# A change to a kernel

A Trainium2 kernel in raw Bass. Each change is traced through the code before it is run; then its result is given, and at the end why.

## The inputs

From the reference program:

~~~python
kernel_name = 'mk_conv_seq_d2_conv_nchw192_r2_9e36c9'
~~~

The reference program's inputs, by name, type and shape:

~~~text
x: float32 [8, 96, 64, 64]
L0_conv_plk_filter: float32 [96, 1, 17, 17]
L0_conv_bn1_gamma: float32 [96]
L0_conv_bn1_beta: float32 [96]
L0_conv_bn1_mean: float32 [96]
L0_conv_bn1_var: float32 [96]
L0_conv_pw_weight: float32 [96, 96]
L0_conv_bn2_gamma: float32 [96]
L0_conv_bn2_beta: float32 [96]
L0_conv_bn2_mean: float32 [96]
L0_conv_bn2_var: float32 [96]
L0_conv_se_w1: float32 [32, 96]
L0_conv_se_b1: float32 [32]
L0_conv_se_w2: float32 [96, 32]
L0_conv_se_b2: float32 [96]
L0_conv_gamma: float32 [1]
L1_conv_ln_g: float32 [96]
L1_conv_ln_b: float32 [96]
L1_conv_W_in: float32 [96, 384]
L1_conv_conv_w: float32 [192, 4]
L1_conv_conv_b: float32 [192]
L1_conv_W_xproj: float32 [192, 38]
L1_conv_W_dt: float32 [6, 192]
L1_conv_b_dt: float32 [192]
L1_conv_A_log: float32 [192, 16]
L1_conv_D: float32 [192]
L1_conv_W_out: float32 [192, 96]
~~~

## The kernel

This version passes the check below. Parts that the changes do not touch are left out, as marked.

~~~python
from contextlib import ExitStack
from functools import partial
import concourse.bass as bass
from concourse import mybir
F32 = mybir.dt.float32
BF16 = mybir.dt.bfloat16
ALU = mybir.AluOpType
ACT = mybir.ActivationFunctionType
AX_X = mybir.AxisListType.X
P = 128
B, C, H, W = 8, 96, 64, 64
L = H * W
BN_EPS = 1e-5
LN_EPS = 1e-5
K = 17
PAD = K // 2
XH = W // 2
SHIFTS = PAD + 1
NEAR = PAD // 2
XP = XH + 2 * NEAR
CB = 4
BATCHES = C // CB
FCOLS = SHIFTS * 2
FROWS = 2 * K
YG = 4
NYG = H // YG
DI = 192
HALF = DI // 2
DS = 16
DR = 6
DCONV = 4
T = 1024
SL = 512
NS = L // SL
CHUNKS = L // T
HALO = DCONV - 1
XN = T + 2 * HALO
GC = P // DS
UNITS = DI // GC
HU = UNITS // 2
QN = 32 // GC
ITERS = B * CHUNKS
# ... lines 43 to 47 left out
def wait(eng, sem, count, when=True):
    if when is True or not isinstance(when, (bool, int)) or when:
        eng.wait_ge(sem, count)
def over_slices(eng, *stages):
    most = max(lead for lead, _ in stages)
    def image(b, last=False):
        for s in range(NS):
            for lead, what in stages:
                if s + lead < NS:
                    what(b, s + lead)
                elif not last:
                    what(b + 1, s + lead - NS)
    for s in range(most):
        for lead, what in stages:
            if s >= most - lead:
                what(0, s - (most - lead))
    image(0)
# ... lines 65 to 70 stand in the diff
def load_exp_ln(nc):
    nc.scalar.add_instruction(mybir.InstLoadActFuncSet(name=nc.get_next_instruction_name(), act_func_set_id=EXP_LN, ins=[], outs=[]))
def convolution(nc, d, hs):
    with ExitStack() as ctx:
        def sb(name, shape, dt=F32):
            return ctx.enter_context(nc.sbuf_tensor(name, shape, dt))
        def sem(name):
            return ctx.enter_context(nc.semaphore(name))
# ... lines 79 to 92 left out
        pw = [ctx.enter_context(nc.psum_tensor(f"pw{i}", [P, SL], F32)) for i in range(2)]
# ... lines 94 to 109 left out
        after = [range(NYG // CB * i, NYG // CB * (i + 1)) for i in range(CB)]
# ... lines 111 to 239 left out
def pointwise(nc, d, hs, gate):
    with ExitStack() as ctx:
        def sb(name, shape, dt=F32):
            return ctx.enter_context(nc.sbuf_tensor(name, shape, dt))
        def sem(name):
            return ctx.enter_context(nc.semaphore(name))
        HID = 32
        GROUPS = B * XH // 4
        GPB = GROUPS // B
# ... lines 249 to 259 left out
        sums = sb("sums", [C, GROUPS])
# ... lines 261 to 279 left out
        loads = [(ident[:, :], d["ident"]), (wpw[:, :], d["pw_t"]), (se1[:, :], d["se_w1_t"]), (se2[:, :], d["se_w2_t"]),
                 (b1[:, :], d["se_b1"].unsqueeze(1)), (b2[:, :], d["se_b2"].unsqueeze(1)),
                 (gam[:, :], d["gamma"].partition_broadcast(C))]
# ... lines 283 to 355 left out
def normalise(nc, d, gate):
    RING = 8
    NM = 4
    with ExitStack() as ctx:
        def sb(name, shape, dt=F32):
            return ctx.enter_context(nc.sbuf_tensor(name, shape, dt))
        def sem(name):
            return ctx.enter_context(nc.semaphore(name))
# ... lines 364 to 381 left out
        stored = [sem(f"ln_stored{i}") for i in range(RING)]
# ... lines 383 to 402 left out
                def load(b, s):
                    r = s % RING
                    after(sp, added, NS * b + s - RING + 1)
                    sp.dma_start(h_in[:, r, :], d["act_scr"][b, :, s * SL:(s + 1) * SL]).then_inc(loaded[r], 16)
                    sp.dma_start(x_in[:, r, :], d["x_tok"][b, :, s * SL:(s + 1) * SL]).then_inc(loaded[r], 16)
# ... lines 408 to 416 left out
                def add(b, s):
                    r = s % RING
                    dve.wait_ge(loaded[r], 32 * (NS // RING * b + s // RING + 1))
                    after(dve, mean_ready, NS * b + s - RING + 1)
                    nc.vector.scalar_tensor_tensor(x1[:, r, :], h_in[:, r, :], gate[:, bass.ds(b, 1)], x_in[:, r, :],
                                                   ALU.mult, ALU.add).then_inc(added, 1)
# ... lines 423 to 462 left out
                def store(b, s):
                    act.wait_ge(affine, NS * b + s + 1)
                    act.dma_start(xn[b, :, HALO + s * SL:HALO + (s + 1) * SL], xo[:, s % RING, :]).then_inc(stored[s % RING], 16)
# ... lines 466 to 475 left out
def tap_rows():
    pieces = []
    for tap in range(DCONV):
        lo = 0
        while lo < C:
# ... lines 481 to 483 left out
            lo = hi
# ... lines 485 to 487 left out
def weights(nc, d, w):
    with ExitStack() as ctx:
        def sb(name, shape, dt=F32):
            return ctx.enter_context(nc.sbuf_tensor(name, shape, dt))
        def sem(name):
            return ctx.enter_context(nc.semaphore(name))
# ... lines 494 to 499 stand in the diff
        a_log = sb("a_log", [P, QN, UNITS])
        ident = sb("ident_w", [P, DI])
        w_loaded = sem("w_loaded")
# ... lines 503 to 505 left out
        loads = []
        for tap, lo, hi, j, at in tap_rows():
            rows = slice(at, at + hi - lo)
            loads.append((w_in[rows, j, :], d["w_in"][lo:hi, 0:DI]))
            loads.append((taps[rows, j, :], d["conv_taps"][tap * DI:(tap + 1) * DI].partition_broadcast(hi - lo)))
# ... lines 511 to 519 stand in the diff
        for k in range(QN):
            rows = slice(32 * k, 32 * k + 32)
            loads.append((w["gather"][rows, :], d["gather"].rearrange("(g s) n -> g s n", s=DS)[:, 0:4, 32 * k:32 * k + 32]))
            for q in range(QN):
                loads.append((a_log[rows, q, :], d["a_log"].rearrange("(g s) n -> g s n", s=DS)[:, 4 * q:4 * q + 4, :]))
        with nc.Block() as block:
            @block.sync
            def _(sp):
                for dst, src in loads[0::2]:
                    sp.dma_start(dst, src).then_inc(w_loaded, 16)
            @block.scalar
            def _(act):
                for dst, src in loads[1::2]:
                    act.dma_start(dst, src).then_inc(w_loaded, 16)
                act.wait_ge(w_loaded, 16 * len(loads))
                for k in range(QN):
                    rows = slice(32 * k, 32 * k + 32)
                    nc.scalar.activation(w["a"][rows, :].rearrange("p (m q) -> p q m", q=QN),
                                         a_log[rows, :, :].rearrange("p q (m k) -> p q m k", k=QN)[:, :, :, k], ACT.Exp).then_inc(a_exp, 1)
                act.wait_ge(a_exp, QN)
# ... lines 540 to 545 stand in the diff
                for q in range(QN):
                    nc.vector.tensor_copy(w["spread"][:, q, :].rearrange("p (c s) -> p c s", s=4),
# ... lines 548 to 553 stand in the diff
                        rows = slice(at, at + hi - lo)
                        last = nc.vector.tensor_copy(to[rows, col:col + 1], vectors[rows, k, col, h:h + 1])
                last.then_inc(skip_ready, 1)
                dve.wait_ge(skip_ready, 1)
                nc.vector.tensor_scalar(w["skip"][:, 0:P], ident[:, 0:P], skip[:, 0:1], None, ALU.mult)
                nc.vector.tensor_scalar(w["skip"][:, P:DI], ident[:, P:DI], skip[:, 1:2], None, ALU.mult)
def scan(nc, d, w):
    with ExitStack() as ctx:
        def sb(name, shape, dt=F32):
            return ctx.enter_context(nc.sbuf_tensor(name, shape, dt))
        def sem(name):
            return ctx.enter_context(nc.semaphore(name))
# ... lines 566 to 571 left out
        NDA, NSLOT, NHR, NHC = 4, 3, 4, 6
# ... lines 573 to 582 left out
        ends = sb("ends", [P, 3, UNITS])
# ... lines 584 to 586 left out
        low = sb("low", [P, SL])
        y_sb = sb("y_sb", [P, SL])
        soft = sb("soft", [P, T + SL])
# ... lines 590 to 595 stand in the diff
        zeroed = sem("zeroed")
        b_spread = sem("b_spread")
        decay_ready = sem("decay_ready")
# ... lines 599 to 602 left out
        carried = sem("carried")
# ... lines 604 to 606 left out
        y_stored = sem("y_stored")
        xn_in = sem("xn_in")
        prep_done = sem("prep_done")
        prep_out = sem("prep_out")
# ... lines 611 to 620 left out
        b_in = {q: sem(f"b_in{q}") for q in POOL_QUADS}
        dt_stored = pair("dt_stored")
# ... lines 623 to 628 stand in the diff
        PART = (slice(0, SL), slice(SL, T), slice(T, T + SL))
        HALVES = (slice(0, T), slice(T, T + SL))
# ... lines 631 to 637 stand in the diff
        XN_AT = 2
        BC_AT, B_RAW_AT, B_SPLIT_STORE_AT, STACK_AT = 4, 7, 12, 15
        B_AT = tuple(11 + i for i in range(len(POOL_QUADS)))
        C_AT = (16, 18, 20, 22)
        DT_STORE_AT = (7, 13)
# ... lines 643 to 648 stand in the diff
        def by_dve(n):
            return sum(1 for m in range(n) if m not in BY_POOL)
# ... lines 651 to 661 left out
        def earlier(lag, u, n, it, dr):
            if isinstance(u, int) and u < lag:
# ... lines 664 to 666 left out
            return u - lag, n - lag + UNITS, it - (1 - dr), 1 - dr
        def later(lead, u, n, it, dr):
# ... lines 669 to 685 stand in the diff
                        n = m + LEAD
                        where = (n, it, dr) if n < UNITS else (n - UNITS, it + dr, 1 - dr)
                        for kind, what in tasks:
                            if kind == "front":
                                what(UNITS * p + n, *where)
# ... lines 691 to 702 stand in the diff
                def ready(*counts):
                    return [c if isinstance(c, int) else sp.snap(sp.to_reg(c)) for c in counts]
                def tokens(it, dr):
                    return it % CHUNKS * T if dr == 0 else it % CHUNKS * -T + (CHUNKS - 1) * T
                def rows_by_four(scr, g):
                    return scr[g, :, :, :].rearrange("c b t -> c (b t)").unsqueeze(1).broadcast_to([32, 4, 2 * T])
                def load_dt(u, n, it, dr):
                    pn = 2 * it + dr
                    stored, free = ready(16 * 4 * (pn + 1), u - 8)
# ... lines 712 to 718 left out
                def load_u(u, n, it, dr):
# ... lines 720 to 726 left out
                    if n == 16:
                        sp.wait_ge(u_stored[1], stored)
                    wait(sp, drive_ready, dve_free, not first)
                    wait(sp, pool_drive, pool_free, not first)
                    r, _ = place(n, dr)
                    sp.dma_start(u_rep[r][:, :, :].rearrange("p b t -> p (b t)"), rows_by_four(d["u_scr"][dr], n // 8)).then_inc(u_in[r], 16)
                def front(u, n, it, dr):
                    if isinstance(u, int) and u == 0:
                        load_dt(0, 0, it, dr)
                        load_u(0, 0, it, dr)
                    if n % 8 == 0:
# ... lines 738 to 752 stand in the diff
                        sp.wait_ge(prep_out, out)
                        for s in range(2):
                            sp.dma_start(bc[:, s * SL:(s + 1) * SL], low[64 * s + 32:64 * s + 64, :]).then_inc(bc_stored, 16)
                    if m == B_RAW_AT:
                        stored, free = ready(32 * (pn + 1), 16 * pn)
                        sp.wait_ge(bc_stored, stored)
                        wait(sp, b_split_stored, free, pn)
                        sp.dma_start(b3[:, 0, :], bc[0:DS, :].rearrange("s (g c) -> (s g) c", c=P)).then_inc(b_raw_in, 16)
                    if m == B_SPLIT_STORE_AT:
                        made, = ready(2 * (pn + 1))
# ... lines 763 to 780 left out
                    for h in range(2):
# ... lines 782 to 792 left out
                        if m == U_STORE_AT[h]:
# ... lines 794 to 797 left out
                            for j in range(4):
# ... lines 799 to 801 left out
                                else:
                                    steps = slice(j // 2 * SL, j // 2 * SL + SL)
                                    sp.dma_start(d["u_scr"][dr][2, :, j % 2, steps], u_sb[rows, T:]).then_inc(u_stored[h], 16)
                def back(m, p, it, dr):
                    if m in Y_STORE_AT:
                        g = Y_STORE_AT.index(m)
                        made, = ready(NG * p + g + 1)
                        sp.wait_ge(y_ready, made)
                        for b in range(2):
                            for i in range(2):
                                at = 32 * (2 * b + i)
# ... lines 813 to 821 stand in the diff
                for q in range(QN):
                    sp.wait_ge(c_in[q], 16 * (LAST + 1))
                for q in POOL_QUADS:
                    sp.wait_ge(b_in[q], 16 * (LAST + 1))
                for h in range(2):
                    sp.wait_ge(dt_stored[h], 16 * 4 * (LAST + 1))
                    sp.wait_ge(u_stored[h], 16 * 4 * (LAST + 1))
# ... lines 829 to 834 left out
            def _(pe):
# ... lines 836 to 849 left out
                def back(m, p, it, dr):
# ... lines 851 to 865 left out
                    if m % 8 == SKIP_AT:
                        for b in range(2):
                            for i in range(2):
                                at = 32 * (2 * b + i)
                                if g < 2:
                                    rows, cols, steps = slice(0, P), slice(64 * g + 32 * b, 64 * g + 32 * b + 32), PART[i]
# ... lines 872 to 878 stand in the diff
                        j = CONV_AT[g].index(m)
                        if j == 0:
# ... lines 881 to 886 stand in the diff
                            for s in range(2):
                                mm = nc.tensor.matmul(prep_ps[64 * s:64 * s + 64, :], w["conv"][:, j, P:DI], xn[:, j, PART[s]],
# ... lines 889 to 898 stand in the diff
                            rows = slice(64 * s, 64 * s + 64)
                            mm = nc.tensor.matmul(prep_ps[rows, :], w["low"][rows, 1, :], xa[dr][rows, PART[2]], start=False, stop=True)
                        mm.then_inc(prep_done, 1)
                    if m in DT_AT:
                        g = DT_AT.index(m)
                        pe.wait_ge(prep_out, NPREP * pn + 4 + g)
                        if g < 2:
                            rows = slice(64 * g, 64 * g + DR)
                            mm = nc.tensor.matmul(prep_ps[:, :], w["dt"][rows, 0:P], low[rows, :], start=True, stop=True)
                        else:
                            for s in range(2):
# ... lines 910 to 916 stand in the diff
                    g, q, b = group(n)
                    by_pool_here = n in BY_POOL
                    places = NSLOT if by_pool_here else NDA
                    wait(act, scanned, u - places + 1, not isinstance(u, int) or u >= places)
                    if n == CARRY_AT:
                        act.wait_ge(kept, u - CARRY_AT)
                    r, loads = place(n, dr)
                    if n % 8 == 0:
                        act.wait_ge(dt_in[r], 16 * (NG * it + loads))
                    col = (2 * g + b) * QN + q
                    to = u_ps[n % NSLOT] if by_pool_here else decay[by_dve(n) % NDA]
                    nc.scalar.activation(to[:, :], dt_rep[r][:, b, :], ACT.Exp, scale=w["a"][:, col:col + 1]).then_inc(decay_ready, 1)
                    if n == CARRY_AT:
                        _, _, itv, drv = earlier(CARRY_AT + 1, u, n, it, dr)
                        at = drv * UNITS + (itv % CHUNKS) // (CHUNKS - 1) * ((2 - drv) * UNITS)
                        nc.scalar.copy(carry[:, drv, :], ends[:, :, :].rearrange("p d n -> p (d n)")[:, bass.ds(at, UNITS)]).then_inc(carried, 1)
# ... lines 933 to 955 stand in the diff
                        wait(act, bc_stored, 32 * pn, pn)
                        nc.scalar.copy(low[:, :], prep_ps[:, :]).then_inc(prep_out, 1)
                    if m in DT_AT:
                        g = DT_AT.index(m)
                        h = g // 2
                        if g != 1:
                            wait(act, u_ready, 2 * (pn - 1) + h + 1, pn)
                            wait(act, dt_stored[h], 64 * pn, pn)
                        act.wait_ge(prep_done, NPREP * pn + 5 + g)
                        nc.scalar.activation(soft[:, PART[g]], prep_ps[:, :], ACT.Abs, bias=w["dt_b"][:, h:h + 1])
                        nc.scalar.activation(dt_sb[:, PART[g]], prep_ps[:, :], ACT.Relu, bias=w["dt_b"][:, h:h + 1]).then_inc(prep_out, 1)
                        if g >= 1:
                            act.wait_ge(prep_out, NPREP * pn + 5 + g)
                            nc.scalar.activation(soft[:, HALVES[h]], soft[:, HALVES[h]], ACT.Exp, scale=-1.0).then_inc(soft_step, 1)
                            act.wait_ge(soft_step, 2 * (2 * pn + h) + 1)
                            nc.scalar.activation(soft[:, HALVES[h]], soft[:, HALVES[h]], ACT.Ln, bias=1.0).then_inc(soft_step, 1)
                def back(n, p, it, dr):
                    if n == 0 or n % 8:
                        return
                    g = n // 8 - 1
# ... lines 976 to 984 stand in the diff
                nc.vector.memset(carry[:, :, :], 0.0).then_inc(summed, NHC)
                nc.vector.memset(ends[:, 2, :], 0.0).then_inc(zeroed, 1)
                dve.wait_ge(zeroed, 1)
                def drive(v, nv, itv, drv):
# ... lines 989 to 992 left out
                    r, loads = place(nv, drv)
                    if nv % 8 == 0:
                        dve.wait_ge(u_in[r], 16 * (NG * itv + loads))
                    dve.wait_ge(b_spread, drives(nv, 2 * itv + drv))
                    nc.vector.tensor_tensor(slot[:, :], slot[:, :], u_rep[r][:, b, :], ALU.mult).then_inc(drive_ready, 1)
                def scan_unit(v, nv, itv, drv):
                    dve.wait_ge(decay_ready, v + 1)
# ... lines 1000 to 1006 stand in the diff
                        dve.wait_ge(pool_drive, pool_drives(nv, 2 * itv + drv))
                        factor, term = slot, drive_p[by_pool(nv) % 2]
                    else:
                        dve.wait_ge(drive_ready, drives(nv, 2 * itv + drv))
                        factor, term = decay[by_dve(nv) % NDA], slot
                    nc.vector.tensor_tensor_scan(hring[nv % NHR][:, ::step], factor[:, ::step], term[:, ::step],
                                                 carry[:, drv, nv:nv + 1], ALU.mult, ALU.add).then_inc(scanned, 1)
                def front(u, n, it, dr):
                    if (was := earlier(DRIVE_LAG, u, n, it, dr)) is not None:
# ... lines 1016 to 1022 stand in the diff
                    if nv not in BY_POOL:
                        return
                    g, q, b = group(nv)
                    r, loads = place(nv, drv)
                    k = by_pool(nv)
                    pool.wait_ge(u_in[r], 16 * (NG * itv + loads))
                    pool.wait_ge(b_in[q], 16 * (2 * itv + drv + 1))
                    was = BY_POOL[k - 2] if k >= 2 else BY_POOL[k - 2] - UNITS
                    wait(pool, scanned, v - (nv - was) + 1, not isinstance(v, int) or v >= nv - was)
                    nc.gpsimd.tensor_tensor(drive_p[k % 2][:, :], u_rep[r][:, b, :], b_rep[q][:, :], ALU.mult).then_inc(pool_drive, 1)
                def front(u, n, it, dr):
# ... lines 1034 to 1036 left out
                    v, nv, itv, drv = was
                    q = group(nv)[1]
                    if nv < 8 and nv % 2 == 0:
                        pool.wait_ge(c_in[q], 16 * (2 * itv + drv + 1))
                    pool.wait_ge(scanned, v + 1)
# ... lines 1042 to 1048 stand in the diff
                            nc.gpsimd.tensor_tensor(dt_sb[:, HALVES[h]], soft[:, HALVES[h]], dt_sb[:, HALVES[h]], ALU.add).then_inc(dt_ready, 1)
                        if m == U_AT[h]:
                            pool.wait_ge(dt_ready, 2 * pn + h + 1)
                            pool.wait_ge(silu_done, pn + 1)
                            wait(pool, u_stored[h], 64 * pn, pn)
                            nc.gpsimd.tensor_tensor(u_sb[:, HALVES[h]], dt_sb[:, HALVES[h]], xa[dr][:, HALVES[h]], ALU.mult).then_inc(u_ready, 1)
                    if m == BSPLIT_AT:
                        pool.wait_ge(b_raw_in, 16 * (pn + 1))
                        nc.gpsimd.tensor_tensor(b3[:, 1, :], b3[:, 0, :], upper(b3[:, 0, :]), ALU.subtract).then_inc(b_split, 1)
                        pool.wait_ge(b_split, 2 * pn + 1)
                        nc.gpsimd.tensor_tensor(b3[:, 2, :], b3[:, 1, :], upper(b3[:, 1, :]), ALU.subtract).then_inc(b_split, 1)
                run(pool, ("front", front), ("prep", prep))
# ... lines 1061 to 1069 stand in the diff
        w_out = sb("w_out", [HALF, 2, C])
        yf = sb("yf", [HALF, R, 2, SL])
        yb = sb("yb", [HALF, R, 2, SL])
        xz = sb("xz", [C, R, SL])
        ys = sb("ys", [HALF, R, 2, SL])
        sz = sb("sz", [HALF, R, 2, SL])
        yg = sb("yg", [HALF, R, 2, SL])
        res = sb("res", [C, R, SL])
# ... lines 1078 to 1080 left out
        o_loaded = [sem(f"o_loaded{i}") for i in range(R)]
        o_stored = [sem(f"o_stored{i}") for i in range(R)]
        y_sum = sem("y_sum")
        z_made = sem("z_made")
        z_silu = sem("z_silu")
        gated = sem("gated")
        projected = sem("projected")
        res_ready = sem("res_ready")
        with nc.Block() as block:
            @block.sync
# ... lines 1091 to 1157 stand in the diff
    return {n: ctx.enter_context(nc.sbuf_tensor("w_" + n, s, t)) for n, (s, t) in shapes.items()}
def vision_mixer_kernel(nc, d):
    d["act_scr"] = nc.dram_tensor("act_scr", [B, C, L], F32, kind="Internal").ap()
    d["xn_scr"] = nc.dram_tensor("xn_scr", [B, C, L + 2 * HALO], F32, kind="Internal").ap()
    d["y_scr"] = [nc.dram_tensor(f"y_scr{i}", [B, DI, L], F32, kind="Internal").ap() for i in range(2)]
    d["dt_scr"] = [nc.dram_tensor(f"dt_scr{i}", [DI // 64, 32, 2, T], F32, kind="Internal").ap() for i in range(2)]
# ... lines 1164 to 1166 left out
    with nc.sbuf_tensor("gate", [C, B], F32) as gate:
        with nc.sbuf_tensor("hs", [P, C * B * XH], F32) as hs:
# ... lines 1169 to 1184 left out
    cols = np.empty((2, K, C, SHIFTS, 2), np.float32)
# ... lines 1186 to 1243 left out
~~~

## The check

Each version is built for the chip and then run in the instruction-level simulator with its race detector on. The run must end, and the outputs must be finite and agree with the reference within bounds. A version can fail by a data race, a semaphore race, a deadlock, NaN or inf, wrong values, a read of memory that it has not written, or a refusal by the build. The simulator fills memory that was never written with NaN and refuses most reads of bytes that still belong to an earlier tile. The race detector takes semaphore waits and drains, with what follows from them, as order. Queue order serves between TensorE's matmuls and transposes, except in the row-tile case below; on another engine it does not order a compute instruction's write after an earlier compute instruction's read, whatever the distance. It also counts as data races, when nothing orders them, two engines on one PSUM bank and 32-partition quadrant, reads included; two matmuls from different row tiles of one tiling mode into one bank and quadrant; and two Pool instructions in which different Q7 cores both read or both write the same 16 partitions, the cores being counted from each operand's start partition. A wait on an engine's compute instruction covers its earlier compute instructions. Most reads of SBUF or PSUM bytes last written under another tensor's name are refused, padding included.

## Change 1, to the kernel above

~~~diff
--- before.py
+++ after.py
@@ -65,6 +65,12 @@
     with eng.Fori(1, B - 1) as b:
         image(b)
     image(B - 1, last=True)
+def over_last(eng, *stages):
+    most = max(lead for lead, _ in stages)
+    for s in range(-most, NS):
+        for lead, what in stages:
+            if 0 <= s + lead < NS:
+                what(s + lead)
 def after(eng, sem, count):
     if not isinstance(count, int) or count > 0:
         eng.wait_ge(sem, count)
@@ -494,6 +500,7 @@
         w_in = sb("w_in", [P, 3, DI])
         taps = sb("taps", [P, 3, DI])
         wx = sb("wx", [P, 2, DR + 2 * DS])
+        out_w = sb("out_w", [P, 2, C])
         states = sb("states", [3 * DS, DS])
         vectors = sb("vectors", [P, 3, 2, 2])
         skip = sb("skip", [P, 2])
@@ -511,9 +518,11 @@
         for col, at, h, lo, hi in channel_rows():
             rows = slice(at, at + hi - lo)
             loads.append((wx[rows, col, :], d["w_x"][lo:hi, h, :]))
+            loads.append((out_w[rows, col, :], d["w_out"][lo:hi, h, :]))
             for k, name in enumerate(("conv_b", "dt_b", "skip")):
                 loads.append((vectors[rows, k, col, :], d[name][lo:hi, :]))
         loads += [(w["dt"][64 * s:64 * s + DR, :], d["w_dt"]) for s in range(2)]
+        loads.append((w["z"][:, :], d["w_in"][:, DI:2 * DI]))
         loads.append((ident[:, 0:P], d["ident"]))
         loads += [(ident[64 * s:64 * s + 64, P:DI], d["ident"][0:64, 0:64]) for s in range(2)]
         loads += [(states[i * DS:(i + 1) * DS, :], d["ident"][0:DS, 0:DS]) for i in range(3)]
@@ -540,6 +549,7 @@
                 nc.scalar.mul(w["a"][:, :], w["a"][:, :], -1.0)
             @block.vector
             def _(dve):
+                nc.vector.memset(w["out"][:, 1:3, :], 0.0)
                 nc.vector.memset(w["low"][:, :, :], 0.0).then_inc(low_zero, 1)
                 dve.wait_ge(w_loaded, 16 * len(loads))
                 nc.vector.tensor_tensor(w["conv"][:, :, :], w_in[:, :, :], taps[:, :, :], ALU.mult)
@@ -548,6 +558,9 @@
                                           states[:, 4 * q:4 * q + 4].unsqueeze(1).broadcast_to([3 * DS, 32, 4]))
                 dve.wait_ge(low_zero, 1)
                 nc.vector.tensor_copy(w["low"][:, :, 0:DR], wx[:, :, 0:DR])
+                nc.vector.tensor_copy(w["out"][:, 0, :], out_w[:, 0, :])
+                for s in range(2):
+                    nc.vector.tensor_copy(w["out"][64 * s:64 * s + 64, 1 + s, :], out_w[64 * s:64 * s + 64, 1, :])
                 nc.vector.tensor_copy(w["low"][:, :, 32:64], wx[:, :, DR:])
                 for k, to in enumerate((w["conv_b"], w["dt_b"], skip)):
                     for col, at, h, lo, hi in channel_rows():
@@ -590,6 +603,11 @@
         dt_sb = sb("dt_sb", [P, T + SL])
         u_sb = sb("u_sb", [P, T + SL])
         b3 = sb("b3", [P, 3, P])
+        y_fwd = sb("y_fwd", [P, SL + SL // 2])
+        y_bwd = sb("y_bwd", [P, SL + SL // 2])
+        z_sb = sb("z_sb", [P, SL + SL // 2])
+        xz = sb("xz", [C, SL])
+        res = sb("res", [C, SL])
         u_ps = [ctx.enter_context(nc.psum_tensor(f"u_ps{i}", [P, 2 * SL], F32)) for i in range(NSLOT)]
         y_ps = ctx.enter_context(nc.psum_tensor("y_ps", [P, SL], F32))
         prep_ps = ctx.enter_context(nc.psum_tensor("prep_ps", [P, SL], F32))
@@ -623,6 +641,15 @@
         u_stored = pair("u_stored")
         dt_in = pair("dt_in")
         u_in = pair("u_in")
+        slice_in = sem("slice_in")
+        z_made = sem("z_made")
+        z_out = sem("z_out")
+        z_silu = sem("z_silu")
+        y_sum = sem("y_sum")
+        gated = sem("gated")
+        projected = sem("projected")
+        res_ready = sem("res_ready")
+        out_stored = sem("out_stored")
         CARRY_AT = 10
         SKIP_AT = 3
         NPREP = 7
@@ -631,7 +658,7 @@
         SILU_AT = 0
         LOW_AT = 2
         DT_AT = (4, 5, 6)
-        CONV_AT = ((8, 9, 10), (12, 13, 14), (16, 17, 18))
+        CONV_AT = ((9, 10, 11), (13, 14, 15), (17, 18, 19))
         SUM_AT = (6, 11)
         U_AT = (8, 13)
         BSPLIT_AT = 10
@@ -643,6 +670,9 @@
         U_STORE_AT = (9, 15)
         TAP_ROWS = tap_rows()
         NG = UNITS // 8
+        SLICE_AT, Z_AT = 14, (21, 22)
+        SUM_Y_AT, GATE_AT, PROJECT_AT, RES_AT, OUT_STORE_AT = 1, 3, 7, 8, 10
+        SLICE_DMAS = 7
         Y_STORE_AT = tuple(8 * (g + 1) + 2 if g < NG - 1 else UNITS for g in range(NG))
         NPD = len(BY_POOL)
         NDD = UNITS - NPD
@@ -669,17 +699,20 @@
             if n + lead < UNITS:
                 return u + lead, n + lead, it, dr
             return u + lead, n + lead - UNITS, it + dr, 1 - dr
+        OUT_LAG = 2 * CHUNKS
+        def slice_of(it):
+            return it // CHUNKS - 1, (it + 1) % CHUNKS * T
         def run(eng, *tasks):
             for kind, pn in (("conv", 0), ("prep", 0), ("conv", 1)):
                 for m in range(UNITS):
                     for has, what in tasks:
                         if has == kind:
-                            what(m, pn, 0, pn)
+                            what(m, pn, 0, pn, False)
             for n in range(LEAD):
                 for kind, what in tasks:
                     if kind == "front":
                         what(n, n, 0, 0)
-            with eng.Fori(0, ITERS) as it:
+            def iteration(it, gates, slices):
                 for dr in range(2):
                     p = 2 * it + dr
                     for m in range(UNITS):
@@ -691,12 +724,21 @@
                             elif kind == "back":
                                 what(m, p, it, dr)
                             elif kind == "prep":
-                                what(m, p + 1, it + dr, 1 - dr)
-                            else:
-                                what(m, p + 2, it + 1, dr)
+                                what(m, p + 1, it + dr, 1 - dr, slices[dr])
+                            elif kind == "conv":
+                                what(m, p + 2, it + 1, dr, slices[dr])
+                            elif kind == "gate" and gates[dr]:
+                                what(m, p + 1 - OUT_LAG, it + dr, 1 - dr)
+                            elif kind == "slice" and slices[dr]:
+                                what(m, p - OUT_LAG, it, dr)
                     for kind, what in tasks:
                         if kind == "back":
                             what(UNITS, p, it, dr)
+            with eng.Fori(0, CHUNKS - 1) as it:
+                iteration(it, (False, False), (False, False))
+            iteration(CHUNKS - 1, (False, True), (False, False))
+            with eng.Fori(CHUNKS, ITERS) as it:
+                iteration(it, (True, True), (True, True))
         with nc.Block() as block:
             @block.sync
             def _(sp):
@@ -738,15 +780,15 @@
                         load_dt(*later(8, u, n, it, dr))
                     if n % 8 == 2:
                         load_u(*later(6, u, n, it, dr))
-                def conv(m, pn, it, dr):
+                def conv(m, pn, it, dr, slicing):
                     if m == XN_AT:
                         it = it if isinstance(it, int) else it % ITERS
                         wait(sp, prep_done, NPREP * (pn - 1) + 3, not isinstance(pn, int) or pn > 0)
                         for tap, lo, hi, j, at in TAP_ROWS:
                             first = tokens(it, dr) + (tap if dr == 0 else 2 * HALO - tap)
                             sp.dma_start(xn[at:at + hi - lo, j, :], d["xn_scr"][it // CHUNKS, lo:hi, bass.ds(first, T)]).then_inc(xn_in, 16)
-                def prep(m, pn, it, dr):
-                    first = isinstance(pn, int)
+                def prep(m, pn, it, dr, slicing):
+                    first = isinstance(pn, int) and pn == 0
                     bc = d["bc_scr"][dr]
                     if m == BC_AT:
                         out, = ready(NPREP * pn + 4)
@@ -813,9 +855,30 @@
                                 row = 32 * (2 * g + b)
                                 sp.dma_start(d["y_scr"][dr][it // CHUNKS, row:row + 32, bass.ds(tokens(it, dr) + i * SL, SL)],
                                              y_sb[at:at + 32, :]).then_inc(y_stored, 16)
-                run(sp, ("front", front), ("prep", prep), ("conv", conv), ("back", back))
+                def gate(m, k, it, dr):
+                    if m == SLICE_AT:
+                        image, at = slice_of(it)
+                        at = at + dr * SL
+                        made, free, stored = ready(2 * k, k, 64 * NG * (k + OUT_LAG - 1))
+                        wait(sp, z_made, made, k)
+                        wait(sp, projected, free, k)
+                        sp.wait_ge(y_stored, stored)
+                        sp.dma_start(xz[:, :], d["xn_scr"][image, :, bass.ds(at + HALO, SL)]).then_inc(slice_in, 16)
+                        for to, scr in ((y_fwd, d["y_scr"][0]), (y_bwd, d["y_scr"][1])):
+                            sp.dma_start(to[:, 0:SL], scr[image, 0:P, bass.ds(at, SL)]).then_inc(slice_in, 16)
+                            for s in range(2):
+                                sp.dma_start(to[64 * s:64 * s + 64, SL:], scr[image, P:DI, bass.ds(at + s * (SL // 2), SL // 2)]).then_inc(slice_in, 16)
+                def slice_out(m, k, it, dr):
+                    if m == OUT_STORE_AT:
+                        image, at = slice_of(it)
+                        made, = ready(k + 1)
+                        sp.wait_ge(res_ready, made)
+                        sp.dma_start(d["out"][image, :, bass.ds(at + dr * SL, SL)], res[:, :]).then_inc(out_stored, 16)
+                run(sp, ("front", front), ("prep", prep), ("conv", conv), ("back", back), ("gate", gate), ("slice", slice_out))
                 LAST = 2 * ITERS
                 sp.wait_ge(y_stored, 16 * 4 * NG * LAST)
+                sp.wait_ge(slice_in, 16 * SLICE_DMAS * (LAST - OUT_LAG + 1))
+                sp.wait_ge(out_stored, 16 * (LAST - OUT_LAG))
                 sp.wait_ge(xn_in, 96 * (LAST + 2))
                 sp.wait_ge(b_raw_in, 16 * (LAST + 1))
                 sp.wait_ge(stack_in[0], 16 * (ITERS + 1))
@@ -872,7 +935,7 @@
                                 else:
                                     rows, cols, steps = slice(64 * i, 64 * i + 64), slice(P + 32 * b, P + 32 * b + 32), PART[2]
                                 nc.tensor.matmul(y_ps[at:at + 32, :], w["skip"][rows, cols], xa[dr][rows, steps], start=False, stop=False)
-                def conv(m, pn, it, dr):
+                def conv(m, pn, it, dr, slicing):
                     for g in range(3):
                         if m not in CONV_AT[g]:
                             continue
@@ -881,6 +944,8 @@
                             if g == 0:
                                 pe.wait_ge(xn_in, 96 * (pn + 1))
                             wait(pe, prep_out, NPREP * pn + g, not isinstance(pn, int) or pn + g > 0)
+                            if g == 0 and slicing:
+                                pe.wait_ge(res_ready, pn - 1 - OUT_LAG)
                         if g < 2:
                             mm = nc.tensor.matmul(prep_ps[:, :], w["conv"][:, j, 0:P], xn[:, j, PART[g]], start=(j == 0), stop=(j == 2))
                         else:
@@ -889,10 +954,12 @@
                                                       start=(j == 0), stop=(j == 2))
                         if j == 2:
                             mm.then_inc(prep_done, 1)
-                def prep(m, pn, it, dr):
+                def prep(m, pn, it, dr, slicing):
                     if m == LOW_AT:
                         pe.wait_ge(silu_done, pn + 1)
                         pe.wait_ge(prep_out, NPREP * pn + 3)
+                        if slicing:
+                            pe.wait_ge(z_out, 2 * (pn - OUT_LAG))
                         for s in range(2):
                             nc.tensor.matmul(prep_ps[64 * s:64 * s + 64, :], w["low"][:, 0, :], xa[dr][:, PART[s]], start=True, stop=False)
                         for s in range(2):
@@ -910,7 +977,27 @@
                                 rows = slice(64 * s, 64 * s + DR)
                                 mm = nc.tensor.matmul(prep_ps[64 * s:64 * s + 64, :], w["dt"][rows, P:DI], low[rows, :], start=True, stop=True)
                         mm.then_inc(prep_done, 1)
-                run(pe, ("front", front), ("back", back), ("prep", prep), ("conv", conv))
+                def gate(m, k, it, dr):
+                    if m == Z_AT[0]:
+                        pe.wait_ge(slice_in, 16 * SLICE_DMAS * (k + 1))
+                        pe.wait_ge(prep_out, NPREP * (k + OUT_LAG + 1) + 3)
+                        nc.tensor.matmul(prep_ps[:, :], w["z"][:, 0:P], xz[:, :], start=True, stop=True).then_inc(z_made, 1)
+                    if m == Z_AT[1]:
+                        pe.wait_ge(z_out, 2 * k + 1)
+                        for s in range(2):
+                            mm = nc.tensor.matmul(prep_ps[64 * s:64 * s + 64, 0:SL // 2], w["z"][:, P:DI], xz[:, s * (SL // 2):(s + 1) * (SL // 2)],
+                                                  start=True, stop=True)
+                        mm.then_inc(z_made, 1)
+                def slice_out(m, k, it, dr):
+                    if m == PROJECT_AT:
+                        pe.wait_ge(gated, k + 1)
+                        pe.wait_ge(prep_out, NPREP * (k + OUT_LAG + 2))
+                        for s in range(2):
+                            cols = slice(s * (SL // 2), (s + 1) * (SL // 2))
+                            nc.tensor.matmul(prep_ps[0:C, cols], w["out"][:, 0, :], y_bwd[:, cols], start=True, stop=False)
+                            mm = nc.tensor.matmul(prep_ps[0:C, cols], w["out"][:, 1 + s, :], y_bwd[:, SL:], start=False, stop=True)
+                        mm.then_inc(projected, 1)
+                run(pe, ("front", front), ("back", back), ("prep", prep), ("slice", slice_out), ("conv", conv), ("gate", gate))
             @block.scalar
             def _(act):
                 def front(u, n, it, dr):
@@ -933,23 +1020,26 @@
                     if (was := earlier(NDA, u, n, it, dr)) is not None:
                         v, nv, itv, drv = was
                         if nv == 0:
-                            wait(act, carried, 2 * itv + drv, not isinstance(v, int))
+                            wait(act, carried, 2 * itv + drv, not isinstance(v, int) or v >= UNITS)
                         end = T - 1 if drv == 0 else 0
                         act.wait_ge(scanned, v + 1)
                         nc.scalar.copy(ends[:, drv, nv:nv + 1], hring[nv % NHR][:, end:end + 1]).then_inc(kept, 1)
-                def conv(m, pn, it, dr):
+                def conv(m, pn, it, dr, slicing):
                     for g in range(3):
                         if m == CONV_AT[g][-1]:
                             wait(act, silu_done, pn, pn)
                             act.wait_ge(prep_done, NPREP * pn + g + 1)
                             nc.scalar.activation(xc[:, PART[g]], prep_ps[:, :], ACT.Identity,
                                                  bias=w["conv_b"][:, g // 2:g // 2 + 1]).then_inc(prep_out, 1)
-                def prep(m, pn, it, dr):
+                def prep(m, pn, it, dr, slicing):
                     if m == SILU_AT:
                         wait(act, y_ready, NG * (pn - 1), pn)
                         wait(act, u_ready, 2 * (pn - 1), pn)
                         act.wait_ge(prep_out, NPREP * pn + 3)
                         nc.scalar.activation(xa[dr][:, :], xc[:, :], ACT.Silu).then_inc(silu_done, 1)
+                        if slicing:
+                            act.wait_ge(z_out, 2 * (pn - OUT_LAG))
+                            nc.scalar.activation(z_sb[:, :], z_sb[:, :], ACT.Silu).then_inc(z_silu, 1)
                         load_exp_ln(nc)
                     if m == LOW_AT:
                         act.wait_ge(prep_done, NPREP * pn + 4)
@@ -976,9 +1066,22 @@
                     act.wait_ge(summed, NHC + UNITS * p + n)
                     act.wait_ge(y_stored, 64 * (NG * p + g))
                     nc.scalar.copy(y_sb[:, :], y_ps[:, :]).then_inc(y_ready, 1)
+                def gate(m, k, it, dr):
+                    if m == Z_AT[0]:
+                        wait(act, gated, k, k)
+                        act.wait_ge(z_made, 2 * k + 1)
+                        nc.scalar.copy(z_sb[:, 0:SL], prep_ps[:, :]).then_inc(z_out, 1)
+                    if m == Z_AT[1]:
+                        act.wait_ge(z_made, 2 * k + 2)
+                        nc.scalar.copy(z_sb[:, SL:], prep_ps[:, 0:SL // 2]).then_inc(z_out, 1)
+                def slice_out(m, k, it, dr):
+                    if m == RES_AT:
+                        act.wait_ge(projected, k + 1)
+                        wait(act, out_stored, 16 * k, k)
+                        nc.scalar.copy(res[:, :], prep_ps[0:C, :]).then_inc(res_ready, 1)
                 act.wait_ge(zeroed, 1)
                 load_exp_ln(nc)
-                run(act, ("back", back), ("front", front), ("prep", prep), ("conv", conv))
+                run(act, ("back", back), ("front", front), ("prep", prep), ("slice", slice_out), ("conv", conv), ("gate", gate))
             @block.vector
             def _(dve):
                 nc.vector.memset(ends[:, 0:2, :], 0.0).then_inc(carried, 1)
@@ -1000,7 +1103,7 @@
                     wait(dve, c_applied, v - NHR + 1, not isinstance(v, int) or v >= NHR)
                     wait(dve, kept, v - NHR + 1, not isinstance(v, int) or v >= NHR)
                     if nv == 0:
-                        wait(dve, carried, 2 * itv + drv, not isinstance(v, int))
+                        wait(dve, carried, 2 * itv + drv, not isinstance(v, int) or v >= UNITS)
                     step = 1 if drv == 0 else -1
                     slot = u_ps[nv % NSLOT]
                     if nv in BY_POOL:
@@ -1016,7 +1119,15 @@
                         drive(*was)
                     if (was := earlier(SCAN_LAG, u, n, it, dr)) is not None:
                         scan_unit(*was)
-                run(dve, ("front", front))
+                def slice_out(m, k, it, dr):
+                    if m == SUM_Y_AT:
+                        dve.wait_ge(slice_in, 16 * SLICE_DMAS * (k + 1))
+                        nc.vector.tensor_tensor(y_fwd[:, :], y_fwd[:, :], y_bwd[:, :], ALU.add).then_inc(y_sum, 1)
+                    if m == GATE_AT:
+                        dve.wait_ge(y_sum, k + 1)
+                        dve.wait_ge(z_silu, k + 1)
+                        nc.vector.tensor_tensor(y_bwd[:, :], y_fwd[:, :], z_sb[:, :], ALU.mult).then_inc(gated, 1)
+                run(dve, ("front", front), ("slice", slice_out))
             @block.gpsimd
             def _(pool):
                 def drive(v, nv, itv, drv):
@@ -1042,7 +1153,7 @@
                     pool.wait_ge(summed, v + 1)
                     nc.gpsimd.tensor_tensor(hc[nv % NHC][:, :], hring[nv % NHR][:, :], c_rep[q][:, :],
                                             ALU.mult).then_inc(c_applied, 1)
-                def prep(m, pn, it, dr):
+                def prep(m, pn, it, dr, slicing):
                     for h in range(2):
                         if m == SUM_AT[h]:
                             pool.wait_ge(soft_step, 2 * (2 * pn + h) + 2)
@@ -1061,9 +1172,9 @@
 def output(nc, d):
     with ExitStack() as ctx:
         def sb(name, shape, dt=F32):
-            return ctx.enter_context(nc.sbuf_tensor(name, shape, dt))
+            return ctx.enter_context(nc.sbuf_tensor("last_" + name, shape, dt))
         def sem(name):
-            return ctx.enter_context(nc.semaphore(name))
+            return ctx.enter_context(nc.semaphore("last_" + name))
         R = 4
         NO = 4
         w_z = sb("w_z", [C, DI])
@@ -1091,67 +1202,67 @@
             def _(sp):
                 sp.dma_start(w_z[:, :], d["w_in"][:, DI:2 * DI]).then_inc(o_weights, 16)
                 sp.dma_start(w_out[:, :, :], d["w_out"]).then_inc(o_weights, 16)
-                def load(b, s):
+                def load(s):
                     r = s % R
-                    after(sp, y_sum, NS * b + s - R + 1)
-                    after(sp, z_made, NS * b + s - R + 1)
+                    after(sp, y_sum, s - R + 1)
+                    after(sp, z_made, s - R + 1)
                     sl = slice(s * SL, (s + 1) * SL)
                     for t, src in ((yf, d["y_scr"][0]), (yb, d["y_scr"][1])):
-                        sp.dma_start(t[:, r, :, :], src[b, :, sl].rearrange("(h c) t -> c h t", h=2)).then_inc(o_loaded[r], 16)
-                    sp.dma_start(xz[:, r, :], d["xn_scr"][b, :, HALO + s * SL:HALO + (s + 1) * SL]).then_inc(o_loaded[r], 16)
-                over_slices(sp, (0, load))
+                        sp.dma_start(t[:, r, :, :], src[B - 1, :, sl].rearrange("(h c) t -> c h t", h=2)).then_inc(o_loaded[r], 16)
+                    sp.dma_start(xz[:, r, :], d["xn_scr"][B - 1, :, HALO + s * SL:HALO + (s + 1) * SL]).then_inc(o_loaded[r], 16)
+                over_last(sp, (0, load))
                 for r in range(R):
-                    sp.wait_ge(o_stored[r], 16 * (B * NS // R))
+                    sp.wait_ge(o_stored[r], 16 * (NS // R))
             @block.gpsimd
             def _(pool):
-                def add(b, s):
+                def add(s):
                     r = s % R
-                    pool.wait_ge(o_loaded[r], 48 * (NS // R * b + s // R + 1))
-                    after(pool, gated, NS * b + s - R + 1)
+                    pool.wait_ge(o_loaded[r], 48 * (s // R + 1))
+                    after(pool, gated, s - R + 1)
                     nc.gpsimd.tensor_tensor(ys[:, r, :, :], yf[:, r, :, :], yb[:, r, :, :], ALU.add).then_inc(y_sum, 1)
-                over_slices(pool, (0, add))
+                over_last(pool, (0, add))
             @block.tensor
             def _(pe):
                 pe.wait_ge(o_weights, 32)
-                def make_z(b, s):
-                    pe.wait_ge(o_loaded[s % R], 48 * (NS // R * b + s // R + 1))
-                    after(pe, z_silu, NS * b + s - 1)
+                def make_z(s):
+                    pe.wait_ge(o_loaded[s % R], 48 * (s // R + 1))
+                    after(pe, z_silu, s - 1)
                     for h in range(2):
                         last = nc.tensor.matmul(pz[s % 2][0:HALF, h * SL:(h + 1) * SL], w_z[:, h * HALF:(h + 1) * HALF],
                                                 xz[:, s % R, :], start=True, stop=True)
                     last.then_inc(z_made, 1)
-                def project(b, s):
-                    pe.wait_ge(gated, NS * b + s + 1)
-                    after(pe, res_ready, NS * b + s - NO + 1)
+                def project(s):
+                    pe.wait_ge(gated, s + 1)
+                    after(pe, res_ready, s - NO + 1)
                     for h in range(2):
                         last = nc.tensor.matmul(po[s % NO][0:C, :], w_out[:, h, :], yg[:, s % R, h, :], start=(h == 0), stop=(h == 1))
                     last.then_inc(projected, 1)
-                over_slices(pe, (2, make_z), (0, project))
+                over_last(pe, (2, make_z), (0, project))
             @block.scalar
             def _(act):
-                def gate(b, s):
-                    act.wait_ge(z_made, NS * b + s + 1)
-                    after(act, gated, NS * b + s - R + 1)
+                def gate(s):
+                    act.wait_ge(z_made, s + 1)
+                    after(act, gated, s - R + 1)
                     nc.scalar.activation(sz[:, s % R, :, :].rearrange("p h t -> p (h t)"), pz[s % 2][0:HALF, :], ACT.Silu).then_inc(z_silu, 1)
-                def store(b, s):
+                def store(s):
                     r = s % R
-                    act.wait_ge(projected, NS * b + s + 1)
-                    after(act, o_stored[r], 16 * (NS // R * b + s // R))
+                    act.wait_ge(projected, s + 1)
+                    after(act, o_stored[r], 16 * (s // R))
                     nc.scalar.copy(res[:, r, :], po[s % NO][0:C, :]).then_inc(res_ready, 1)
-                    act.wait_ge(res_ready, NS * b + s + 1)
-                    act.dma_start(d["out"][b, :, s * SL:(s + 1) * SL], res[:, r, :]).then_inc(o_stored[r], 16)
-                over_slices(act, (3, gate), (0, store))
+                    act.wait_ge(res_ready, s + 1)
+                    act.dma_start(d["out"][B - 1, :, s * SL:(s + 1) * SL], res[:, r, :]).then_inc(o_stored[r], 16)
+                over_last(act, (3, gate), (0, store))
             @block.vector
             def _(dve):
-                def multiply(b, s):
+                def multiply(s):
                     r = s % R
-                    dve.wait_ge(y_sum, NS * b + s + 1)
-                    dve.wait_ge(z_silu, NS * b + s + 1)
-                    after(dve, projected, NS * b + s - R + 1)
+                    dve.wait_ge(y_sum, s + 1)
+                    dve.wait_ge(z_silu, s + 1)
+                    after(dve, projected, s - R + 1)
                     nc.vector.tensor_tensor(yg[:, r, :, :], ys[:, r, :, :], sz[:, r, :, :], ALU.mult).then_inc(gated, 1)
-                over_slices(dve, (0, multiply))
+                over_last(dve, (0, multiply))
 def mixer_weights(nc, ctx):
-    shapes = {"conv": ([P, 3, DI], F32), "low": ([P, 2, 64], F32), "dt": ([64 + DR, DI], F32),
+    shapes = {"conv": ([P, 3, DI], F32), "z": ([C, DI], F32), "out": ([P, 3, C], F32), "low": ([P, 2, 64], F32), "dt": ([64 + DR, DI], F32),
               "a": ([P, UNITS], F32),
               "spread": ([3 * DS, QN, P], BF16), "gather": ([P, 32], F32),
               "conv_b": ([P, 2], F32), "dt_b": ([P, 2], F32), "skip": ([P, DI], F32)}
~~~

### Trace

1. Hunks in order.
   - `over_last` is added, for slices of one image.
   - `weights`: `out_w`, loads for `out_w` and `w["z"]`, a memset and copies into `w["out"]`.
   - `scan` gains `y_fwd`, `y_bwd`, `z_sb`, `xz`, `res`, and nine semaphores.
   - CONV_AT moves one slot later; new slots Z_AT (21, 22), PROJECT_AT 7 and others.
   - `run` splits into Fori 0..2, a static iteration 3, and Fori 4..31, with gate and slice tasks.
   - SP, PE, ACT and DVE get gate/slice code; `prep_ps` is shared with z and the projection.
   - The `carried` waits and `first` in SP's `prep` handle static integers.
   - `output` handles only image B-1, under the prefix `last_`; `mixer_weights` gains "z" and "out".

2. Weights. The memset of `w["out"][:, 1:3, :]` precedes the `low` memset, which increments `low_zero`. `dve.wait_ge(low_zero, 1)` stands before the copies and covers the earlier memset, so the overwrite is ordered. Plane 1+s holds 64 rows of weights and 64 zero rows, plane 0 all 128 channels. `out_w` follows the same `channel_rows()` pieces as `vectors`, whose two columns fill `[P, 2]` biases. That helper's body is left out. All loads add to `w_loaded`, and its wait uses `16 * len(loads)`, so the new DMAs are counted.

3. Which slice goes where? UNITS is 24, CHUNKS 4, OUT_LAG 8. The first gate is p=7 (it=3, dr=1): k=0, it argument 4, dr 0. `slice_of(4)` gives image 0, token 1024. Forward chunk 1 is pass 2 and backward chunk 1 is pass 5. SP waits `64 * NG * 7` on `y_stored`, which is passes 0..6, so both exist. At it=7 the slice is chunk 0; its backward part is pass 7, and the k=6 gate waits for passes 0..12. The next image starts at k=8, p=15: chunk 1 of image 1, forward pass 10, backward pass 13, waited through pass 14. The last gate is p=63, k=56, image 7, chunk 1, which is in range. It is loaded but not projected; stored k runs 0..55, images 0..6. `output` does image 7. The final wait of 57 loads matches LAST - OUT_LAG + 1.

4. Can `y_stored` be filled by a later pass? ACT waits `64 * (NG * p + g)` before overwriting `y_sb`, and SP stores only after `y_ready`. Group g+1's increments therefore follow full completion of group g. The count names definite passes.

5. `slice_in`: one `xz` DMA plus two times three makes 7, equal to SLICE_DMAS. Load k waits `z_made` 2k, so `xz` has been read by both z halves, and `projected` k, which follows `gated` and so the reads of `y_fwd` and `y_bwd`. No increments for k+1 can arrive before the consumers of k pass.

6. `prep_ps`, middle pass p=20. `prep` has pn=21: low, then three dt outputs, ending at prep_out 154. PROJECT, k=12, waits `NPREP * (12 + 8 + 2)` = 154. ACT copies at m=8 after `projected` 13. The conv for pn=22 at m=9 waits `res_ready` 22-1-8 = 13. Its three outputs reach 157. Z at m=21, k=13, waits 7*22+3 = 157. The second z waits `z_out` 27, after ACT's first copy. In pass 21 LOW has pn=22 and waits `z_out` 2*14 = 28, both copies. Each PE writer therefore waits for the preceding ACT reader of this bank and quadrant. `prep_done` receives no increments from the new matmuls, so the waits 7*pn+g+1 remain valid.

7. First trips of that chain: the k=0 z is made in pass 7, and `slices` is true from pass 8, whose LOW waits `z_out` 2 and whose conv waits `res_ready` 1. Pass 7 itself projects nothing and its conv needs no such wait.

8. PSUM flags. The projection's s=0 group starts and stops before s=1 starts. The second start clears bits of the bank, not data, as the Trainium skill's PSUM page says, so columns 0:256 keep their finished sums. The accumulating matmul then finds set bits in its own columns. The two z matmuls of 64 output rows occupy different quadrants. K=96 and K=128 start at partition 0, and the operands agree: s=0 takes rows 0..63 with tokens 0..255, and s=1 the other rows and tokens.

9. SBUF hazards on the new buffers. ACT's Silu on `z_sb` waits both `z_out` copies; DVE waits `z_silu`; the next copy waits `gated` k. DVE's product waits `y_sum`, which orders both its read of the sum and the overwrite of `y_bwd`. `res` is rewritten after `out_stored` 16k. Silu comes before `load_exp_ln`, so the later Exp and Ln get their set back.

10. Could the new waits form a cycle? DVE m=3 waits ACT m=0; PE m=7 waits DVE m=3 and ACT m=6; ACT m=8 waits PE m=7; SP m=10 waits ACT m=8. SP's load at m=14 serves DVE m=1 of the next pass. PE z at 21 waits ACT 19, and ACT 21 and 22 follow PE. All go forward in slot order. The front tasks run LEAD ahead; LEAD and the lags are left out. ACT's front needs DVE scans only two or three units back, which DVE reaches before blocking at m=3 unless SCAN_LAG is large.

11. The static iteration 3 supplies integers, for example v=168. The old tests `not isinstance(v, int)` would skip a real `carried` wait; both now add `or v >= UNITS`. SP's `first` now needs pn == 0. Other printed tests have forms such as `or u >= places`, `or v >= NHR` or `or v >= nv - was`. The definition of `first` in `load_u` is left out, so its behaviour with integers cannot be closed here.

12. `output`: `o_loaded` 48*(s//R+1), `o_stored` 16*(NS//R) = 32, and ring waits with b dropped. `over_last` runs s from -most and skips slices out of range. PE leads by 2, ACT by 3. `make_z(s)` waits `z_silu` s-1, which ACT has given without waiting for a later projection. The prefix avoids "w_z" and "w_out", now held by `mixer_weights`.

13. Space. `scan` adds 3*3072 + 2*2048 = 13312 bytes per partition and the weights 1920 more. The full total cannot be formed, since many buffer shapes are left out. PSUM gains nothing: 6 + 1 + 1 banks.

14. Forecast: no printed line gives a fault. The riskiest access is the projection and z sharing `prep_ps`, closed by `pe.wait_ge(res_ready, pn - 1 - OUT_LAG)` and `pe.wait_ge(z_out, 2 * (pn - OUT_LAG))`. The remaining doubts are the SBUF total and the unseen integer tests in the static iteration. A pass is expected.

Verdict before the run: it passes the check (chance of passing: 72 in 100).

### Result

The version passed the check. It also gave the right result on a Trainium2 chip.

## Why change 1 passed

A near version failed with a data race:

~~~text
PsumBankConflict: PSUM bank conflict (core 0): PE WRITE(prep_ps) and the earlier PE WRITE(prep_ps) both use PSUM bank 7, partitions 0-31, and nothing orders them: the earlier instruction is PE instruction #3959 and engine PE is only synchronized with PE instructions through #3951. PSUM collision: two Tensor Engine matmuls from different row tiles (stationary operands at SBUF partitions 0 and 64, tiling mode 64x128) write the same PSUM bank quadrant (partitions 0-95 and 0-95) without ordering. The PE array runs different row tiles of one tiling mode concurrently; on trn2 this is NRT error 1004 (PSUM_COLLISION) at 4 or more fp32 columns per matmul and silently wrong sums at 1-2 columns.
[cut]
~~~

From that version to this one:

~~~diff
--- before.py
+++ after.py
@@ -501,4 +501,5 @@
         taps = sb("taps", [P, 3, DI])
         wx = sb("wx", [P, 2, DR + 2 * DS])
+        out_w = sb("out_w", [P, 2, C])
         states = sb("states", [3 * DS, DS])
         vectors = sb("vectors", [P, 3, 2, 2])
@@ -518,5 +519,5 @@
             rows = slice(at, at + hi - lo)
             loads.append((wx[rows, col, :], d["w_x"][lo:hi, h, :]))
-            loads.append((w["out"][rows, col, :], d["w_out"][lo:hi, h, :]))
+            loads.append((out_w[rows, col, :], d["w_out"][lo:hi, h, :]))
             for k, name in enumerate(("conv_b", "dt_b", "skip")):
                 loads.append((vectors[rows, k, col, :], d[name][lo:hi, :]))
@@ -549,4 +550,5 @@
             @block.vector
             def _(dve):
+                nc.vector.memset(w["out"][:, 1:3, :], 0.0)
                 nc.vector.memset(w["low"][:, :, :], 0.0).then_inc(low_zero, 1)
                 dve.wait_ge(w_loaded, 16 * len(loads))
@@ -557,4 +559,7 @@
                 dve.wait_ge(low_zero, 1)
                 nc.vector.tensor_copy(w["low"][:, :, 0:DR], wx[:, :, 0:DR])
+                nc.vector.tensor_copy(w["out"][:, 0, :], out_w[:, 0, :])
+                for s in range(2):
+                    nc.vector.tensor_copy(w["out"][64 * s:64 * s + 64, 1 + s, :], out_w[64 * s:64 * s + 64, 1, :])
                 nc.vector.tensor_copy(w["low"][:, :, 32:64], wx[:, :, DR:])
                 for k, to in enumerate((w["conv_b"], w["dt_b"], skip)):
@@ -991,6 +996,5 @@
                             cols = slice(s * (SL // 2), (s + 1) * (SL // 2))
                             nc.tensor.matmul(prep_ps[0:C, cols], w["out"][:, 0, :], y_bwd[:, cols], start=True, stop=False)
-                            mm = nc.tensor.matmul(prep_ps[0:C, cols], w["out"][64 * s:64 * s + 64, 1, :], y_bwd[64 * s:64 * s + 64, SL:],
-                                                  start=False, stop=True)
+                            mm = nc.tensor.matmul(prep_ps[0:C, cols], w["out"][:, 1 + s, :], y_bwd[:, SL:], start=False, stop=True)
                         mm.then_inc(projected, 1)
                 run(pe, ("front", front), ("back", back), ("prep", prep), ("slice", slice_out), ("conv", conv), ("gate", gate))
@@ -1259,5 +1263,5 @@
                 over_last(dve, (0, multiply))
 def mixer_weights(nc, ctx):
-    shapes = {"conv": ([P, 3, DI], F32), "z": ([C, DI], F32), "out": ([P, 2, C], F32), "low": ([P, 2, 64], F32), "dt": ([64 + DR, DI], F32),
+    shapes = {"conv": ([P, 3, DI], F32), "z": ([C, DI], F32), "out": ([P, 3, C], F32), "low": ([P, 2, 64], F32), "dt": ([64 + DR, DI], F32),
               "a": ([P, UNITS], F32),
               "spread": ([3 * DS, QN, P], BF16), "gather": ([P, 32], F32),
~~~

The easiest place to break was the projection's second matmul. The last 64 of the 192 inner channels (`P:DI`), which the projection contracts over, sit folded over two partition halves: half s holds tokens of half s. The near version multiplied `w["out"][64 * s:64 * s + 64, 1, :]` by `y_bwd[64 * s:64 * s + 64, SL:]`, so s=0 and s=1 used stationary operands at partitions 0 and 64, two row tiles of the 64x128 mode. Both wrote `prep_ps[0:C, cols]`, the same bank and quadrants, with different columns. The message names bank 7, partitions 0 and 64, and output 0-95; the operands identify these lines, very likely the s=0 and s=1 second matmuls.

The rule is in the message and on the Trainium skill's PSUM page: different row tiles of one tiling mode may not write one bank and quadrant unsynchronised, and queue order between them does not serve.

This version reads all 128 partitions: `w["out"][:, 1 + s, :], y_bwd[:, SL:]`. Every projection matmul is then a full-height one, so no second row tile exists. The result stays right because `nc.vector.memset(w["out"][:, 1:3, :], 0.0)` and the copies into rows `64 * s:64 * s + 64` of plane 1+s leave zero weights against the other half's tokens. Disjoint columns alone would not have helped.

The trace in hindsight. Step 2 (zero planes) and step 8 (K=128 at partition 0) hold the facts that decide it, but neither asks about row tiles: the full height is recorded only as operand agreement. Step 14 named the sharing of `prep_ps` between projection and z as riskiest; that sharing is ordered, but it is not where the near version failed. Recounted: 154, 157, 13, 27 and 28 for p=20, 57 loads, 13312 and 1920 bytes agree with the code. Step 10 has one miscount: `wait(act, scanned, u - places + 1, ...)` with `places` 3 or 4 asks for the scan three or four units back, not two or three; the wait is looser than the step says, so its conclusion stands. 

Steps 2, 10, 11 and 13 rested partly on left-out lines (`channel_rows()`, the lags, `first` in `load_u`, buffer shapes); the pass settles those doubts for the build and simulator, and the correct chip run adds that this version also works there.

To carry over. When a matmul's operands are sliced to 64 partitions at `64 * s` and the outputs share a PSUM bank and quadrant, check whether different row tiles write there without a wait, even into disjoint columns; full-height operands with zeroed weights avoid it.
